# A change to a kernel

A Trainium2 kernel in raw Bass. Each change is traced through the code before it is run; then its result is given, and at the end why.

## The inputs

The reference program's inputs, by name, type and shape:

~~~text
L0_attn_a_x: float32 [16, 256, 128]
L0_attn_a_w_in: float32 [384, 128]
L0_attn_a_b_in: float32 [384]
L0_attn_a_w_out: float32 [128, 128]
L0_attn_a_b_out: float32 [128]
L0_attn_b_W_x: float32 [128, 96]
L0_attn_b_W_dt: float32 [64, 128]
L0_attn_b_b_dt: float32 [128]
L0_attn_b_A_log: float32 [128, 16]
L0_attn_b_D: float32 [128]
L0_attn_b_W_out: float32 [128, 128]
L0_attn_b_b_out: float32 [128]
L0_ffn_gate_w: float32 [128, 8]
L0_ffn_w1: float32 [8, 128, 512]
L0_ffn_w2: float32 [8, 512, 128]
~~~

## The kernel

This version passes the check below. Parts that the changes do not touch are left out, as marked.

~~~python
from contextlib import ExitStack
import concourse.bass as bass
from concourse import mybir
P = 128
F32 = mybir.dt.float32
F32R = mybir.dt.float32r
U32 = mybir.dt.uint32
I32 = mybir.dt.int32
ALU = mybir.AluOpType
ACT = mybir.ActivationFunctionType
AX = mybir.AxisListType
LN_EPS = 1e-5
SCAN_EPS = 1e-12
class Progress:
    def __init__(self, sem, events):
        self.sem, self.events, self.told = sem, events, 0
    def at(self, event, b):
# ... lines 18 to 23 stand in the diff
    def __init__(self, *parts):
        self.parts = parts
    def of(self, event):
        return next(p for p in self.parts if event in p.events)
    def at(self, event, b):
        return self.of(event).at(event, b)
    def done(self, event):
        return self.of(event).done(event)
def moe_hybrid_kernel(nc, x, wqkT, wvT, b_qk, b_v, woT, b_o, W_x, W_dt, b_dt, A_logT, D_skip, W_out, b_out2,
                      gate_w, w1, w2, out):
    NSEQ, L, D = x.shape
    T = L // P
    H = 16
    DH = D // H
    E, _, FF = w1.shape
    FC = FF // P
    R = W_dt.shape[0]
    N = A_logT.shape[0] // D
    SCALE = float(DH) ** -0.5
    assert D == P and T == 2 and FC == 4 and E == 8 and N == 16
# ... lines 44 to 59 stand in the diff
    x_v = x.rearrange("b (c p) d -> b p c d", p=P)
    out_v = out.rearrange("b (c p) d -> b p c d", p=P)
    ctx = ExitStack()
    with ctx:
        def sb(name, shape, dt=F32):
            return ctx.enter_context(nc.sbuf_tensor(name, shape, dt))
        def bank(name):
            return ctx.enter_context(nc.psum_tensor(name, [P, 512], F32))
        def sem(name):
# ... lines 69 to 77 stand in the diff
        tick = sb("tick", [P, 3])
        copy_rows = sb("copy_rows", [P, 4])
# ... lines 80 to 96 left out
        X = sb("X", [P, NSEQ, T, P])
# ... lines 98 to 122 left out
        SLOTS, REC_SLOTS = 4, 6
# ... lines 124 to 129 left out
        p_mv = sb("p_mv", [P, T, 2])
        p_lv = sb("p_lv", [P, T])
        p_rs = sb("p_rs", [P, T])
# ... lines 133 to 159 stand in the diff
        hid = sb("hid", [P, 2, FF])
# ... lines 161 to 167 stand in the diff
        sc = [bank(f"sc_bank{n}") for n in range(NSC)]
        ma = bank("mix_bank")
        mp = bank("prep_bank")
# ... lines 171 to 173 left out
        w_ring = [sem(f"w_ring{n}") for n in range(WR)]
        c_pool, c_dve, c_act = sem("const_pool"), sem("const_dve"), sem("const_act")
# ... lines 176 to 182 stand in the diff
        rounds = range(ROUNDS)
        GROUP_HALVES = range(1, 1 + HG)
# ... lines 185 to 192 left out
        def in_halves(group, v, score, later=0):
            events = []
# ... lines 195 to 224 left out
        scan_pool = Parts(Progress(sem("scan_pool"), ["uD", "xb"] + order_events(ORDER[0] + ORDER[1])),
                          Progress(sem("scan_tail_pool"), order_events(ORDER[2]) + ["yD"]))
        ROUTE = ["diff", "hot", "sum", "rec", "w", "inc", "gt", "nb", "iend", "ist", "a1", "a2", "a3", "a4", "posf", "pos", "le", "cnt", "eb"]
        prep_dve, prep_act, prep_pe, route_dve, route_act, route_pe, comb_dve = ({} for _ in range(7))
        for ly in (1, 2):
            prep_dve[ly] = Progress(sem(f"prep{ly}_dve"), ["st0", "stats0", "stats1", "xn0", "xn", "top0", "top1", "topi"])
            prep_act[ly] = Progress(sem(f"prep{ly}_act"), ["ln", "rstd", "xnT"])
            prep_pe[ly] = Progress(sem(f"prep{ly}_pe"), ["xnT", "lg"])
            route_dve[ly] = Progress(sem(f"route{ly}_dve"), ROUTE)
# ... lines 234 to 248 stand in the diff
            tail_a[b + 1 if b < FILL else FILL + 1 + 2 * (b - FILL)] = b
# ... lines 250 to 270 stand in the diff
            for progress, event, b in uses:
                if has(b):
                    eng.wait_ge(*progress.at(event, b))
                    return
        def run(phase):
            for n in range(PHASES):
                phase(n)
        last_round = [max(r for r in rounds if r % NSC == n) for n in range(NSC)]
# ... lines 279 to 284 stand in the diff
            return rings[:, SLOTS + k % REC_SLOTS]
        def quarter(k):
            return k // 4, slice((k % 4) * 512, (k % 4 + 1) * 512), range((k % 4) * 4, (k % 4) * 4 + 4)
        block = ctx.enter_context(nc.Block())
        @block.sync
# ... lines 290 to 314 stand in the diff
            for dst, src in ((wqk_s, wqkT), (wv_s, wvT), (bqk_s, b_qk), (wo_s, woT)):
                sp.dma_start(dst[:], src).then_inc(w_attn, 16)
            for dst, src in ((bv_s, b_v), (bo_s, b_o)):
                sp.dma_start(dst[:], src.partition_broadcast(P)).then_inc(w_attn, 16)
            sp.dma_start(gate_s[:], gate_w).then_inc(w_gate, 16)
            for b in range(1, NSEQ):
                sp.dma_start(X[:, b], x_v[b]).then_inc(s_xin[b], 16)
            for e in range(E):
                sp.dma_start(wcat[e][:, 0:FF], w1[e]).then_inc(w_cat, 16)
                sp.dma_start(wcat[e][:, FF:2 * FF].rearrange("f (k d) -> f k d", k=FC),
                             w2[e].rearrange("(k f) d -> f k d", f=P)).then_inc(w_cat, 16)
            sp.wait_ge(c_pool, CONSTS)
            sp.dma_start(xg_v, stage[:]).then_inc(s_zero, 16)
            sp.wait_ge(w_cat, 16 * 2 * E)
            sp.wait_ge(s_zero, 16)
            for r, (ly, g) in enumerate(RUNS):
# ... lines 331 to 343 stand in the diff
        W_SCAN = 16 * 7
        @block.gpsimd
        def _(pool):
# ... lines 347 to 350 left out
            pool.memset(ident[:], 0.0).then_inc(c_pool, 1)
            pool.memset(upto[:], 1.0).then_inc(c_pool, 1)
            pool.memset(after[:], 1.0).then_inc(c_pool, 1)
            pool.memset(ones[:], 1.0).then_inc(c_pool, 1)
# ... lines 355 to 364 stand in the diff
            pool.wait_ge(c_pool, CONSTS - 3)
            pool.affine_select(out=ident[:], in_=ident[:], compare_op=ALU.not_equal, fill=1.0, base=0,
                               pattern=[[-1, P]], channel_multiplier=1).then_inc(c_pool, 1)
            pool.affine_select(out=upto[:], in_=upto[:], compare_op=ALU.is_ge, fill=0.0, base=0,
                               pattern=[[1, P]], channel_multiplier=-1).then_inc(c_pool, 1)
            pool.affine_select(out=after[:], in_=after[:], compare_op=ALU.is_gt, fill=0.0, base=0,
                               pattern=[[-1, P]], channel_multiplier=1).then_inc(c_pool, 1)
# ... lines 372 to 413 left out
            def scan_rest(b):
                pool.wait_ge(*scan_dve.at("u", b))
                wait_latest(pool, (scan_pool, "yD", b - 1))
                pool.tensor_tensor(uD[:], u_s[:], D_s[:].unsqueeze(1).broadcast_to([P, T, P]),
                                   ALU.mult).then_inc(*scan_pool.done("uD"))
                pool.tensor_tensor(X[:, b], X[:, b], bout_s[:].unsqueeze(1).broadcast_to([P, T, P]),
                                   ALU.add).then_inc(*scan_pool.done("xb"))
            def scan_skip(b):
                pool.wait_ge(*scan_pool.at("y1", b))
                pool.tensor_tensor(y_s[:], y_s[:], uD[:], ALU.add).then_inc(*scan_pool.done("yD"))
# ... lines 424 to 448 stand in the diff
                scatter_rows(n, 0, 4)
                if n in tail_s:
                    scan_order(tail_s[n], ORDER[2][:1])
                if n in head:
                    attn_residual(head[n])
                if n in tail_s:
                    scan_order(tail_s[n], ORDER[2][1:])
                    scan_skip(tail_s[n])
                for b in final.get(n, []):
# ... lines 458 to 460 left out
                if n == 0:
                    pool.wait_ge(c_act, 1)
                    pool.tensor_scalar(Abc[:], Abc[:], -1.0, None, ALU.mult).then_inc(c_pool, 1)
                    pool.wait_ge(c_pool, CONSTS + 1)
                if n in front:
                    scan_rest(front[n])
# ... lines 467 to 477 stand in the diff
        @block.scalar
        def _(act):
            act.preload_act_table_set("natural_log_exp_and_others")
            act.wait_ge(c_pool, CONSTS)
# ... lines 482 to 489 left out
            def attn_qk(b, g):
# ... lines 491 to 493 left out
                for n in range(2):
                    last = act.activation(qk[:, g, n, :], qk_bank(g)[:, n * L:(n + 1) * L], ACT.Identity, bias=bqk_m[:, g, n:n + 1],
                                          scale=copy_rows[:, LOW_COPY[n]:LOW_COPY[n] + 1])
                last.then_inc(*attn_act.done(f"qk{g}"))
            def attn_exp(b, r):
                act.wait_ge(*attn_dve.at(f"max{r}", b))
                for c in range(T):
                    last = act.activation(sc[r % NSC][:, c * L:(c + 1) * L], sc[r % NSC][:, c * L:(c + 1) * L], ACT.Exp, bias=nmx[:, c, r:r + 1],
# ... lines 502 to 527 left out
            def scan_L(b, k):
                act.wait_ge(*scan_act.at(f"E{k}", b))
                if k >= REC_SLOTS:
                    last = k - REC_SLOTS
# ... lines 532 to 543 left out
            def scan_yT(b):
                act.wait_ge(*scan_pe.at("yT", b))
                act.activation(yTs[:], mp[:, 0:L], ACT.Copy).then_inc(*scan_act.done("yT"))
            def prep_xnT(ly, b):
                act.wait_ge(*prep_pe[ly].at("xnT", b))
# ... lines 549 to 561 stand in the diff
                o = AT_LATE if a is not None else 0
                for half in range(HALVES + 1):
                    if n == 0 and half == HALVES:
                        act.wait_ge(w_scan, W_SCAN)
                        act.activation(Abc[:], Abc[:], ACT.Exp).then_inc(c_act, 1)
# ... lines 567 to 588 left out
                    if half == 7 and ct is not None:
                        rstd(prep_act[2], prep_dve[2], ct, p_mv, p_lv, p_rs)
                    if half == 7 and n + 1 in head:
                        rstd(attn_act, attn_dve, head[n + 1], a_mv, a_lv, a_rs)
                    if half == 8 and ct is not None:
# ... lines 594 to 603 stand in the diff
                        for r in attn_rounds(half - 1):
# ... lines 605 to 607 left out
                for b in final.get(n, []):
                    act.wait_ge(*comb_dve[2].at("x", b))
                    act.dma_start(out_v[b], X[:, b]).then_inc(s_out, 16)
            run(phase)
        @block.vector
        def _(dve):
# ... lines 614 to 631 left out
            def normalise(progress, act_progress, b, mv, rs, dst, events):
                dve.wait_ge(*act_progress.at("rstd", b))
                for c in range(T):
                    dve.tensor_scalar(dst[:, c, :], X[:, b, c, :], mv[:, c, 0:1], rs[:, c:c + 1], ALU.subtract,
                                      ALU.mult).then_inc(*progress.done(events[c]))
# ... lines 637 to 641 left out
            def attn_qk(b, g):
                dve.wait_ge(*attn_act.at(f"qk{g}", b))
                for n in range(2):
                    last = dve.scalar_tensor_tensor(out=qk[:, g, n, :], in0=qk_bank(g)[:, n * L:(n + 1) * L],
# ... lines 646 to 691 left out
            def scan_inputs(b, k):
# ... lines 693 to 697 left out
                for n in states:
                    e = exp_slot(k)[:, (n % 4) * D:(n % 4 + 1) * D]
                    last = dve.scalar_tensor_tensor(out=Pw[:, c, n * D:(n + 1) * D], in0=e, scalar=bc[:, c, n:n + 1], in1=du[:, c, :], op0=ALU.mult, op1=ALU.mult)
                last.then_inc(*scan_dve.done(f"P{k}"))
            def scan_weigh(b, k):
# ... lines 703 to 705 left out
                for n in states:
                    s = slice((n % 4) * D, (n % 4 + 1) * D)
                    last = dve.scalar_tensor_tensor(out=rec_slot(k)[:, s], in0=sc[k % NSC][:, s], scalar=bc[:, c, N + n:N + n + 1],
                                                    in1=rec_slot(k)[:, s], op0=ALU.mult, op1=ALU.mult)
                last.then_inc(*scan_dve.done(f"X{k}"))
            def scan_add(b):
                dve.wait_ge(*scan_pe.at("out", b))
                dve.wait_ge(*scan_pool.at("xb", b))
                dve.tensor_tensor(X[:, b], mp[:, 0:T * P].rearrange("p (c d) -> p c d", c=T), X[:, b],
                                  ALU.add).then_inc(*scan_dve.done("x3"))
            def prep_stats(ly, b):
# ... lines 717 to 728 stand in the diff
                    dve.max(top[ly][:, q * T + c, :], mp[:, L + c * E:L + (c + 1) * E]).then_inc(*pr.done(f"top{c}"))
                dve.wait_ge(*pr.at("top1", b))
                dve.memset(tick[:, 2:3], 0.0)
                for c in range(T):
                    last = dve.max_index(topi[ly][:, q * T + c, :], top[ly][:, q * T + c, :], mp[:, L + c * E:L + (c + 1) * E])
# ... lines 734 to 761 stand in the diff
                dve.wait_ge(*ro.at("nb", g))
# ... lines 763 to 822 stand in the diff
                for half in range(HALVES + 1):
# ... lines 824 to 844 left out
                    if half == 6 and ct is not None:
                        scan_add(ct)
                        prep_stats(2, ct)
                    if half == 7 and ct is not None:
                        prep_norm(2, ct)
                    if half == 7 + o and at is not None:
# ... lines 851 to 872 stand in the diff
                        scan_weigh(c, half - 12)
# ... lines 874 to 891 left out
        def _(pe):
# ... lines 893 to 897 left out
            def transposes(dst, src, progress, event):
                for c in range(T):
                    last = pe.transpose(dst[:, c * P:(c + 1) * P], src[:, c, :], ident[:])
                last.then_inc(*progress.done(event))
# ... lines 902 to 913 left out
            def token_products(dst, srcT, w, progress, event):
                for c in range(T):
                    last = pe.matmul(dst[:, c * P:(c + 1) * P], srcT[:, c * P:(c + 1) * P], w[:], start=True, stop=True)
# ... lines 917 to 964 left out
            def scan_xdbl(b):
                pe.wait_ge(*scan_act.at("uT", b))
                pe.matmul(ma[0:R, 0:L], wx_s[:, 0:R], uT[:], start=True, stop=True)
                for c in range(T):
                    o = L + c * 2 * N
                    last = pe.matmul(ma[:, o:o + 2 * N], uT[:, c * P:(c + 1) * P], wx_s[:, R:R + 2 * N], start=True, stop=True)
# ... lines 971 to 979 left out
            def scan_sums(n, b, k):
# ... lines 981 to 992 left out
                for m, (w, v) in enumerate(products):
                    last = pe.matmul(sc[k % NSC][:], w[:], v, start=(m == 0), stop=(m == len(products) - 1))
                last.then_inc(*scan_pe.done(f"S{k}"))
            def scan_yT(n, b):
# ... lines 997 to 1001 left out
                transposes(mp, y_s, scan_pe, "yT")
            def scan_proj(b):
                pe.wait_ge(*scan_act.at("yT", b))
# ... lines 1005 to 1012 stand in the diff
                    last = pe.matmul(mp[:, L + c * E:L + (c + 1) * E], p_xnT[:, c * P:(c + 1) * P], gate_s[:], start=True, stop=True)
# ... lines 1014 to 1064 stand in the diff
                for half in range(HALVES):
                    if half == 0 and a is not None:
# ... lines 1067 to 1075 left out
                    if half == 6 and ct is not None:
                        scan_proj(ct)
# ... lines 1078 to 1080 left out
                        prep_logits(1, at)
                    if half == 8 and ct is not None:
# ... lines 1083 to 1092 stand in the diff
                    run_half(n, half)
                    if half < 3 and ct is not None:
                        scan_sums(n, ct, 5 + half)
# ... lines 1096 to 1110 left out
def kernel(**inputs):
# ... lines 1112 to 1116 left out
    D = a["L0_attn_a_x"].shape[-1]
# ... lines 1118 to 1140 left out
    for name in _DRAM:
        v = _np.ascontiguousarray(host[name])
        arrays[f"in_{name}"] = v
        args.append(nc.dram_tensor(f"in_{name}", v.shape, _mybir.dt.from_np(v.dtype), kind="ExternalInput").ap())
    shape = a["L0_attn_a_x"].shape
    args.append(nc.dram_tensor("out_0", shape, F32, kind="ExternalOutput").ap())
# ... lines 1147 to 1149 left out
~~~

## The check

Each version is built for the chip and then run in the instruction-level simulator with its race detector on. The run must end, and the outputs must be finite and agree with the reference within bounds. A version can fail by a data race, a semaphore race, a deadlock, NaN or inf, wrong values, a read of memory that it has not written, or a refusal by the build. The simulator fills memory that was never written with NaN and refuses most reads of bytes that still belong to an earlier tile.

## Change 1, to the kernel above

~~~diff
--- before.py
+++ after.py
@@ -18,6 +18,16 @@
         return self.sem, b * len(self.events) + (self.events.index(event) + 1)
     def done(self, event):
         assert self.events[self.told % len(self.events)] == event, (event, self.events[self.told % len(self.events)])
+        self.told += 1
+        return self.sem, 1
+class Runs:
+    def __init__(self, sem, events):
+        self.sem, self.events, self.told = sem, events, 0
+        self.flat = [(r, e) for r, names in enumerate(events) for e in names]
+    def at(self, event, r):
+        return self.sem, self.flat.index((r, event)) + 1
+    def done(self, event, r):
+        assert self.flat[self.told] == (r, event), (self.flat[self.told], r, event)
         self.told += 1
         return self.sem, 1
 class Parts:
@@ -44,16 +54,28 @@
     HALVES = 16
     NSC = 3
     ROUNDS = H
-    GS = 4
-    NG = NSEQ // GS
     K = 2
-    GT = GS * T
-    NSLOT = GT * K
-    NB = (NSLOT * P - E) // P + E
-    STORES = -(-NB // 4)
+    GROUPS = {1: (4, 4, 4, 4), 2: (6, 6, 3, 1)}
+    group_of = {ly: [(g, q) for g, n in enumerate(sizes) for q in range(n)] for ly, sizes in GROUPS.items()}
+    GT = {ly: T * max(sizes) for ly, sizes in GROUPS.items()}
+    GTM = max(GT.values())
+    def slots_of(ly, g):
+        return GROUPS[ly][g] * T * K
+    def blocks_of(ly, g):
+        return (slots_of(ly, g) * P - E) // P + E
+    def last_of_group(ly, b):
+        g, q = group_of[ly][b]
+        return q == GROUPS[ly][g] - 1
+    RUNS = [(1, 0), (1, 1), (1, 2), (2, 0), (1, 3), (2, 1), (2, 2), (2, 3)]
+    NBS = [blocks_of(*run) for run in RUNS]
+    FIRST = [sum(NBS[:r]) for r in range(len(RUNS))]
+    NSLOTS = [slots_of(*run) for run in RUNS]
+    NB = max(NBS)
+    STORES = [-(-n // 4) for n in NBS]
+    SEGS = sorted(set(NSLOTS))
     WR = 4
-    FILL = 2 * GS
-    CONSTS = 6 + 2 * E + 24 + 3 + 3
+    FILL = 8
+    CONSTS = 6 + 2 * E + NB + 1 + 2 * len(SEGS) + 3
     HG = 4
     LOW_COPY = (2, 1)
     CHUNKS = T * N * D // 512
@@ -69,9 +91,9 @@
             return ctx.enter_context(nc.semaphore(name))
         ident = sb("ident", [P, P])
         upto = sb("upto", [P, P])
-        seg = sb("seg", [P, E, NSLOT])
+        seg = {n: sb(f"seg{n}", [P, E, n]) for n in SEGS}
         thr = sb("thr", [P, E])
-        iotab = sb("iotab", [P, 24])
+        iotab = sb("iotab", [P, NB])
         after = sb("after", [P, P])
         ones = sb("ones", [P, P])
         iota8 = sb("iota8", [P, E])
@@ -133,27 +155,27 @@
         p_xnT = sb("p_xnT", [P, L])
         xnb, top, topi, eb, gbuf, pos, tw = ({} for _ in range(7))
         for ly in (1, 2):
-            xnb[ly] = sb(f"xnb{ly}", [P, 2, GT, P])
-            top[ly] = sb(f"top{ly}", [P, GT, 8])
-            topi[ly] = sb(f"topi{ly}", [P, GT, 8], U32)
-            eb[ly] = sb(f"eb{ly}", [P, 24], I32)
+            xnb[ly] = sb(f"xnb{ly}", [P, 2, GT[ly], P])
+            top[ly] = sb(f"top{ly}", [P, GT[ly], 8])
+            topi[ly] = sb(f"topi{ly}", [P, GT[ly], 8], U32)
+            eb[ly] = sb(f"eb{ly}", [P, NB], I32)
             gbuf[ly] = sb(f"gbuf{ly}", [P, 2, T, K, P])
-            pos[ly] = sb(f"pos{ly}", [P, 2, NSLOT], U32)
-            tw[ly] = sb(f"tw{ly}", [P, 2, GT, K])
-        tdiff = sb("tdiff", [P, GT, K])
-        texp = sb("texp", [P, GT, K])
-        tsum = sb("tsum", [P, GT])
-        trec = sb("trec", [P, GT])
-        hot = sb("hot", [P, E, NSLOT])
-        inc = sb("inc", [P, E, NSLOT])
-        rk = sb("rk", [P, E, NSLOT])
+            pos[ly] = sb(f"pos{ly}", [P, 2, GT[ly] * K], U32)
+            tw[ly] = sb(f"tw{ly}", [P, 2, GT[ly], K])
+        tdiff = sb("tdiff", [P, GTM, K])
+        texp = sb("texp", [P, GTM, K])
+        tsum = sb("tsum", [P, GTM])
+        trec = sb("trec", [P, GTM])
+        hot_b = sb("hot", [P, E * GTM * K])
+        inc_b = sb("inc", [P, E * GTM * K])
+        rk_b = sb("rk", [P, E * GTM * K])
         gt = sb("gt", [P, E, E])
         nb = sb("nb", [P, E])
         iend = sb("iend", [P, E])
         ist = sb("ist", [P, E])
-        posf = sb("posf", [P, NSLOT])
-        le = sb("le", [P, 24, E])
-        cnt = sb("cnt", [P, 24])
+        posf = sb("posf", [P, GTM * K])
+        le = sb("le", [P, NB, E])
+        cnt = sb("cnt", [P, NB])
         stage = sb("stage", [P, NB, P])
         wring = sb("wring", [P, WR, 2, FF])
         xT = sb("xT", [P, 2, P])
@@ -161,7 +183,7 @@
         eos = sb("eos", [P, 2, 4 * P])
         wcat = nc.dram_tensor("wcat", [E, P, 2 * FF], F32).ap()
         xg = nc.dram_tensor("xg", [NB * P, P], F32).ap()
-        yg = {(ly, n): nc.dram_tensor(f"yg{ly}{n}", [NB * P, P], F32).ap() for ly in (1, 2) for n in range(2)}
+        yg = {(ly, n): nc.dram_tensor(f"yg{ly}{n}", [blocks_of(ly, n) * P, P], F32).ap() for ly in (1, 2) for n in range(2)}
         xg_v = xg.rearrange("(b p) d -> p b d", p=P)
         hb = [bank("h_bank0"), bank("h_bank1")]
         eo = bank("eo_bank")
@@ -176,7 +198,7 @@
         s_xin = [sem(f"xin_loaded{n}") for n in range(NSEQ)]
         s_zero = sem("xg_zeroed")
         s_scat = sem("rows_scattered")
-        s_xg = [sem(f"stage_loaded{n}") for n in range(STORES)]
+        s_xg = [sem(f"stage_loaded{n}") for n in range(max(STORES))]
         s_yg = [sem(f"rows_stored{n}") for n in range(2)]
         s_g = {(ly, n): sem(f"gathered{ly}{n}") for ly in (1, 2) for n in range(2)}
         s_out = sem("out_stored")
@@ -234,15 +256,25 @@
             route_act[ly] = Progress(sem(f"route{ly}_act"), ["texp"])
             route_pe[ly] = Progress(sem(f"route{ly}_pe"), ["cnt"])
             comb_dve[ly] = Progress(sem(f"comb{ly}_dve"), ["k0", "x"])
-        blocks = range(NB)
-        run_pe = Progress(sem("run_pe"), ["T0"] + [e for b in blocks for e in [f"up{b}"] + ([f"T{b + 1}"] if b + 1 < NB else [])
-                                                   + ([f"dn{b - 1}"] if b else [])] + [f"dn{NB - 1}"])
-        run_act = Progress(sem("run_act"), [f"h{b}" for b in blocks])
-        run_dve = Progress(sem("run_dve"), ["xT0"] + [e for b in blocks for e in ([f"xT{b + 1}"] if b + 1 < NB else [])
-                                                      + ([f"eo{(b - 2) // 4}"] if b % 4 == 1 and b > 4 else [])] + [f"eo{STORES - 1}"])
-        RUNS = [(1, 0), (1, 1), (1, 2), (2, 0), (1, 3), (2, 1), (2, 2), (2, 3)]
-        RUN_FIRST = {(1, 0): (6, 1, 40), (1, 1): (10, 1, 60), (1, 2): (17, 1, 46), (2, 0): (20, 1, 46), (1, 3): (25, 1, 30),
-                     (2, 1): (27, 1, 30), (2, 2): (30, 1, 30), (2, 3): (34, 0, 25)}
+        run_pe = Runs(sem("run_pe"), [["T0"] + [e for b in range(n) for e in [f"up{b}"] + ([f"T{b + 1}"] if b + 1 < n else [])
+                                                + ([f"dn{b - 1}"] if b else [])] + [f"dn{n - 1}"] for n in NBS])
+        run_act = Runs(sem("run_act"), [[f"h{b}" for b in range(n)] for n in NBS])
+        run_dve = Runs(sem("run_dve"), [["xT0"] + [e for b in range(n) for e in ([f"xT{b + 1}"] if b + 1 < n else [])
+                                                   + ([f"eo{(b - 2) // 4}"] if b % 4 == 1 and b > 4 else [])] + [f"eo{s - 1}"]
+                                        for n, s in zip(NBS, STORES)])
+        def block_at(n):
+            r = max(r for r in range(len(RUNS)) if FIRST[r] <= n)
+            return r, n - FIRST[r]
+        def rows_scattered(r):
+            return 16 * sum(NSLOTS[:r + 1])
+        def stage_loads(r, j):
+            return 16 * sum(1 for s in STORES[:r + 1] if j < s)
+        def stores_done(r, j):
+            return 16 * (sum(len(range(j % 2, s, 2)) for s in STORES[:r]) + j // 2 + 1)
+        def all_stored(r, parity):
+            return 16 * sum(len(range(parity, s, 2)) for s in STORES[:r + 1])
+        RUN_FIRST = {(1, 0): (6, 1, 40), (1, 1): (10, 1, 60), (1, 2): (17, 1, 60), (2, 0): (22, 1, 46), (1, 3): (25, 1, 30),
+                     (2, 1): (30, 1, 31), (2, 2): (33, 0, 21), (2, 3): (34, 4, 13)}
         head, tail_a, front, tail_s, final = ({} for _ in range(5))
         for b in range(NSEQ):
             head[b if b < FILL else FILL + 2 * (b - FILL)] = b
@@ -250,21 +282,21 @@
             f = FILL + 1 + 2 * b if b < FILL else 3 * FILL + (b - FILL)
             front[f] = b
             tail_s[f + 1] = b
-        for g, n in enumerate(([23, 24, 25, 26], [29, 30, 31, 31], [32, 33, 33, 33], [36, 36, 36, 36])):
-            for q in range(GS):
-                final.setdefault(n[q], []).append(GS * g + q)
-        PHASES = 37
+        for b, n in enumerate((26, 27, 28, 29, 30, 31, 32, 32, 33, 33, 33, 33, 35, 35, 35, 35)):
+            final.setdefault(n, []).append(b)
+        PHASES = 36
         def run_events(n, half):
             events = []
             for r, run in enumerate(RUNS):
                 p, h, halves = RUN_FIRST[run]
                 k = (n - p) * HALVES + half - h
-                events += [(r, e) for e in range(NB + 2) if e * (halves - 1) // (NB + 1) == k]
+                events += [(r, e) for e in range(NBS[r] + 2) if e * (halves - 1) // (NBS[r] + 1) == k]
             return events
         def scatter_of(n):
-            return [(ly, b // GS) for ly, at in ((1, tail_a), (2, tail_s)) for b in [at.get(n - 1)] if b is not None and b % GS == GS - 1]
+            return [(ly, group_of[ly][b][0]) for ly, at in ((1, tail_a), (2, tail_s)) for b in [at.get(n - 1)]
+                    if b is not None and last_of_group(ly, b)]
         def mp_free_after(ly, b):
-            return (route_dve[ly], "a2", b // GS) if b % GS == GS - 1 else (prep_dve[ly], "topi", b)
+            return (route_dve[ly], "a2", group_of[ly][b][0]) if last_of_group(ly, b) else (prep_dve[ly], "topi", b)
         def has(b):
             return not isinstance(b, int) or 0 <= b < NSEQ
         def wait_latest(eng, *uses):
@@ -279,6 +311,8 @@
         last_chunk = [max(k for k in chunks if k % NSC == n) for n in range(NSC)]
         def qk_bank(g):
             return (ma, mp)[g % 2]
+        def by_expert(t, ly, g):
+            return t[:, 0:E * slots_of(ly, g)].rearrange("p (e j) -> p e j", e=E)
         def exp_slot(k):
             return rings[:, k % SLOTS]
         def rec_slot(k):
@@ -290,25 +324,26 @@
         def _(sp):
             def load_block_weights(r, b):
                 ly = RUNS[r][0]
-                n = r * NB + b
+                n = FIRST[r] + b
                 if n >= WR:
-                    sp.wait_ge(*run_pe.at(f"dn{(n - WR) % NB}", (n - WR) // NB))
+                    before, at = block_at(n - WR)
+                    sp.wait_ge(*run_pe.at(f"dn{at}", before))
                 e = sp.value_load(eb[ly][0:1, b:b + 1], min_val=0, max_val=E - 1)
                 sp.dma_start(wring[:, n % WR].rearrange("p a f -> p (a f)"),
                              wcat[bass.ds(e, 1)].rearrange("o p f -> p (o f)")).then_inc(w_ring[n % WR], 16)
             def load_stage(r, j):
                 if j == 0:
-                    sp.wait_ge(s_scat, 16 * NSLOT * (r + 1))
+                    sp.wait_ge(s_scat, rows_scattered(r))
                     if r:
-                        sp.wait_ge(*run_pe.at(f"T{NB - 1}", r - 1))
-                n = slice(4 * j, min(4 * j + 4, NB))
+                        sp.wait_ge(*run_pe.at(f"T{NBS[r - 1] - 1}", r - 1))
+                n = slice(4 * j, min(4 * j + 4, NBS[r]))
                 sp.dma_start(stage[:, n], xg_v[:, n]).then_inc(s_xg[j], 16)
             def store_rows(r, j):
                 ly, g = RUNS[r]
                 if j == 0 and g >= 2:
-                    sp.wait_ge(*comb_dve[ly].at("x", GS * (g - 2) + GS - 1))
+                    sp.wait_ge(*comb_dve[ly].at("x", sum(GROUPS[ly][:g - 1]) - 1))
                 sp.wait_ge(*run_dve.at(f"eo{j}", r))
-                n = min(4, NB - 4 * j)
+                n = min(4, NBS[r] - 4 * j)
                 sp.dma_start(yg[ly, g % 2].rearrange("(b p) d -> p b d", p=P)[:, 4 * j:4 * j + n],
                              eos[:, j % 2, 0:n * P].rearrange("p (b d) -> p b d", d=P)).then_inc(s_yg[j % 2], 16)
             sp.dma_start(X[:, 0], x_v[0]).then_inc(s_xin[0], 16)
@@ -331,13 +366,13 @@
                 sp.wait_ge(*route_dve[ly].at("eb", g))
                 for b in range(WR):
                     load_block_weights(r, b)
-                for j in range(STORES):
+                for j in range(STORES[r]):
                     load_stage(r, j)
-                for b in range(WR, NB):
+                for b in range(WR, NBS[r]):
                     load_block_weights(r, b)
                     if b % 4 == 3 and b >= 7:
                         store_rows(r, (b - 7) // 4)
-                for j in range((NB - 8) // 4 + 1, STORES):
+                for j in range((NBS[r] - 8) // 4 + 1, STORES[r]):
                     store_rows(r, j)
             sp.wait_ge(s_out, 16 * NSEQ)
         W_ATTN = 16 * 6
@@ -355,10 +390,11 @@
             for e in range(E):
                 pool.memset(iota8[:, e:e + 1], float(e)).then_inc(c_pool, 1)
                 pool.memset(thr[:, e:e + 1], float(P * e)).then_inc(c_pool, 1)
-            for b in range(24):
+            for b in range(NB):
                 pool.memset(iotab[:, b:b + 1], float(b)).then_inc(c_pool, 1)
-            pool.memset(seg[:, :, 0:1], 0.0).then_inc(c_pool, 1)
-            pool.memset(seg[:, :, 1:], 1.0).then_inc(c_pool, 1)
+            for n in SEGS:
+                pool.memset(seg[n][:, :, 0:1], 0.0).then_inc(c_pool, 1)
+                pool.memset(seg[n][:, :, 1:], 1.0).then_inc(c_pool, 1)
             pool.memset(stage[:], 0.0).then_inc(c_pool, 1)
             pool.memset(ln_eps[:], LN_EPS).then_inc(c_pool, 1)
             pool.memset(scan_eps[:], SCAN_EPS).then_inc(c_pool, 1)
@@ -424,25 +460,27 @@
             def scatter_rows(n, first, last):
                 for ly, g in scatter_of(n):
                     r = RUNS.index((ly, g))
+                    if last is None:
+                        last = NSLOTS[r]
                     if first == 0:
                         pool.wait_ge(*route_dve[ly].at("pos", g))
                         if r:
-                            for j in range(STORES):
-                                pool.wait_ge(s_xg[j], 16 * r)
+                            for j in range(STORES[r - 1]):
+                                pool.wait_ge(s_xg[j], stage_loads(r - 1, j))
                         else:
                             pool.wait_ge(s_zero, 16)
-                    for m in range(first, last):
+                    for m in range(first, min(last, NSLOTS[r])):
                         pool.indirect_dma_start(xg, bass.IndirectOffsetOnAxis(ap=pos[ly][:, g % 2, m:m + 1], axis=0),
                                                 xnb[ly][:, g % 2, m // K], None).then_inc(s_scat, 16)
             def gather_rows(ly, b):
-                g = b // GS
+                g, q = group_of[ly][b]
                 r = RUNS.index((ly, g))
                 for n in range(2):
-                    pool.wait_ge(s_yg[n], 16 * (STORES // 2) * (r + 1))
+                    pool.wait_ge(s_yg[n], all_stored(r, n))
                 wait_latest(pool, (comb_dve[ly], "x", b - 2))
                 for c in range(T):
                     for k in range(K):
-                        n = ((b % GS) * T + c) * K + k
+                        n = (q * T + c) * K + k
                         pool.indirect_dma_start(gbuf[ly][:, b % 2, c, k], None, yg[ly, g % 2],
                                                 bass.IndirectOffsetOnAxis(ap=pos[ly][:, g % 2, n:n + 1], axis=0)).then_inc(s_g[ly, b % 2], 16)
             def phase(n):
@@ -467,11 +505,11 @@
                     scatter_rows(n, 4, 8)
                     for k in chunks:
                         scan_exponents(front[n], k)
-                        scatter_rows(n, 8 + k, 9 + k)
+                        scatter_rows(n, 8 + 2 * k, 10 + 2 * k)
                     for k in (1, 2, 3):
                         scan_sum(front[n], k)
                 else:
-                    scatter_rows(n, 4, NSLOT)
+                    scatter_rows(n, 4, None)
                 if n + 1 in front and n < FILL + 1:
                     gather_rows(1, front[n + 1])
             run(phase)
@@ -549,13 +587,14 @@
                 act.activation(p_xnT[:], mp[:, 0:L], ACT.Copy).then_inc(*prep_act[ly].done("xnT"))
             def route_exp(ly, g):
                 act.wait_ge(*route_dve[ly].at("diff", g))
-                act.activation(texp[:], tdiff[:], ACT.Exp).then_inc(*route_act[ly].done("texp"))
+                n = GROUPS[ly][g] * T
+                act.activation(texp[:, 0:n], tdiff[:, 0:n], ACT.Exp).then_inc(*route_act[ly].done("texp"))
             def hidden(r, b):
                 act.wait_ge(*run_pe.at(f"up{b}", r))
-                act.activation(hid[:, b % 2], hb[b % 2][:], ACT.Relu).then_inc(*run_act.done(f"h{b}"))
+                act.activation(hid[:, b % 2], hb[b % 2][:], ACT.Relu).then_inc(*run_act.done(f"h{b}", r))
             def run_half(n, half):
                 for r, e in run_events(n, half):
-                    if 1 <= e <= NB:
+                    if 1 <= e <= NBS[r]:
                         hidden(r, e - 1)
             def phase(n):
                 a, at, c, ct = (m.get(n) for m in (head, tail_a, front, tail_s))
@@ -594,10 +633,10 @@
                         prep_xnT(2, ct)
                     if half == 8 and c is not None:
                         scan_R(c)
-                    if half == 9 + o and at is not None and at % GS == GS - 1:
-                        route_exp(1, at // GS)
-                    if half == 11 and ct is not None and ct % GS == GS - 1:
-                        route_exp(2, ct // GS)
+                    if half == 9 + o and at is not None and last_of_group(1, at):
+                        route_exp(1, group_of[1][at][0])
+                    if half == 11 and ct is not None and last_of_group(2, ct):
+                        route_exp(2, group_of[2][ct][0])
                     if 9 <= half and c is not None:
                         scan_exps(c, half - 9)
                     if a is not None:
@@ -717,12 +756,12 @@
                 dve.wait_ge(*(attn_dve.at("x1", b) if ly == 1 else scan_dve.at("x3", b)))
                 stats(prep_dve[ly], b, p_st, p_mv)
             def prep_norm(ly, b):
-                g, q = b // GS, b % GS
+                g, q = group_of[ly][b]
                 if q == 0 and g >= 2:
-                    dve.wait_ge(s_scat, 16 * NSLOT * (RUNS.index((ly, g - 2)) + 1))
-                normalise(prep_dve[ly], prep_act[ly], b, p_mv, p_rs, xnb[ly][:, b // GS % 2, q * T:(q + 1) * T], ("xn0", "xn"))
+                    dve.wait_ge(s_scat, rows_scattered(RUNS.index((ly, g - 2))))
+                normalise(prep_dve[ly], prep_act[ly], b, p_mv, p_rs, xnb[ly][:, g % 2, q * T:(q + 1) * T], ("xn0", "xn"))
             def prep_top(ly, b):
-                pr, q = prep_dve[ly], b % GS
+                pr, q = prep_dve[ly], group_of[ly][b][1]
                 dve.wait_ge(*prep_pe[ly].at("lg", b))
                 dve.memset(tick[:, 1:2], 0.0)
                 for c in range(T):
@@ -734,28 +773,34 @@
                 last.then_inc(*pr.done("topi"))
             def route_hot(ly, g):
                 ro = route_dve[ly]
-                dve.wait_ge(*prep_dve[ly].at("topi", GS * g + GS - 1))
-                dve.tensor_tensor(tdiff[:], top[ly][:, :, 0:K], top[ly][:, :, 0:1].broadcast_to([P, GT, K]),
+                dve.wait_ge(*prep_dve[ly].at("topi", sum(GROUPS[ly][:g + 1]) - 1))
+                n = GROUPS[ly][g] * T
+                dve.tensor_tensor(tdiff[:, 0:n], top[ly][:, 0:n, 0:K], top[ly][:, 0:n, 0:1].broadcast_to([P, n, K]),
                                   ALU.subtract).then_inc(*ro.done("diff"))
-                dve.tensor_tensor(hot[:].rearrange("p e (c k) -> p e c k", k=K), topi[ly][:, :, 0:K].unsqueeze(1).broadcast_to([P, E, GT, K]),
-                                  iota8[:].unsqueeze(2).unsqueeze(3).broadcast_to([P, E, GT, K]), ALU.is_equal).then_inc(*ro.done("hot"))
+                dve.tensor_tensor(by_expert(hot_b, ly, g).rearrange("p e (c k) -> p e c k", k=K),
+                                  topi[ly][:, 0:n, 0:K].unsqueeze(1).broadcast_to([P, E, n, K]),
+                                  iota8[:].unsqueeze(2).unsqueeze(3).broadcast_to([P, E, n, K]), ALU.is_equal).then_inc(*ro.done("hot"))
             def route_weights(ly, g):
                 ro = route_dve[ly]
                 dve.wait_ge(*route_act[ly].at("texp", g))
-                dve.tensor_reduce(tsum[:], texp[:], AX.X, ALU.add).then_inc(*ro.done("sum"))
+                n = GROUPS[ly][g] * T
+                dve.tensor_reduce(tsum[:, 0:n], texp[:, 0:n], AX.X, ALU.add).then_inc(*ro.done("sum"))
                 dve.wait_ge(*ro.at("sum", g))
-                dve.reciprocal(trec[:], tsum[:]).then_inc(*ro.done("rec"))
+                dve.reciprocal(trec[:, 0:n], tsum[:, 0:n]).then_inc(*ro.done("rec"))
                 dve.wait_ge(*ro.at("rec", g))
-                dve.tensor_tensor(tw[ly][:, g % 2], texp[:], trec[:].unsqueeze(2).broadcast_to([P, GT, K]), ALU.mult).then_inc(*ro.done("w"))
+                dve.tensor_tensor(tw[ly][:, g % 2, 0:n], texp[:, 0:n], trec[:, 0:n].unsqueeze(2).broadcast_to([P, n, K]),
+                                  ALU.mult).then_inc(*ro.done("w"))
             def route_slots(ly, g):
                 ro = route_dve[ly]
-                n = E * NSLOT
+                w = slots_of(ly, g)
+                n = E * w
                 pre, tot = (mp[:, o:o + n].rearrange("p (e j) -> p e j", e=E) for o in (0, n))
+                inc, rk = by_expert(inc_b, ly, g), by_expert(rk_b, ly, g)
                 dve.wait_ge(*route_pe[ly].at("cnt", g))
-                dve.tensor_tensor_scan(inc[:].rearrange("p e j -> p (e j)"), seg[:].rearrange("p e j -> p (e j)"), mp[:, n:2 * n],
+                dve.tensor_tensor_scan(inc_b[:, 0:n], seg[w][:].rearrange("p e j -> p (e j)"), mp[:, n:2 * n],
                                        0.0, ALU.mult, ALU.add).then_inc(*ro.done("inc"))
                 dve.wait_ge(*ro.at("inc", g))
-                dve.tensor_tensor(gt[:], inc[:, :, NSLOT - 1:NSLOT].broadcast_to([P, E, E]), thr[:].unsqueeze(1).broadcast_to([P, E, E]),
+                dve.tensor_tensor(gt[:], inc[:, :, w - 1:w].broadcast_to([P, E, E]), thr[:].unsqueeze(1).broadcast_to([P, E, E]),
                                   ALU.is_gt).then_inc(*ro.done("gt"))
                 dve.wait_ge(*ro.at("gt", g))
                 dve.tensor_reduce(nb[:], gt[:], AX.X, ALU.add).then_inc(*ro.done("nb"))
@@ -763,60 +808,60 @@
                 dve.tensor_tensor_scan(iend[:], ones[:, 0:E], nb[:], 0.0, ALU.mult, ALU.add).then_inc(*ro.done("iend"))
                 dve.wait_ge(*ro.at("iend", g))
                 dve.tensor_tensor(ist[:], iend[:], nb[:], ALU.subtract).then_inc(*ro.done("ist"))
-                dve.tensor_tensor(rk[:], tot, inc[:], ALU.subtract).then_inc(*ro.done("a1"))
+                dve.tensor_tensor(rk, tot, inc, ALU.subtract).then_inc(*ro.done("a1"))
                 dve.wait_ge(*ro.at("a1", g))
-                dve.tensor_tensor(rk[:], pre, rk[:], ALU.subtract).then_inc(*ro.done("a2"))
+                dve.tensor_tensor(rk, pre, rk, ALU.subtract).then_inc(*ro.done("a2"))
                 dve.wait_ge(*ro.at("a2", g))
-                dve.scalar_tensor_tensor(out=rk[:], in0=ist[:].unsqueeze(2).broadcast_to([P, E, NSLOT]), scalar=float(P), in1=rk[:],
+                dve.scalar_tensor_tensor(out=rk, in0=ist[:].unsqueeze(2).broadcast_to([P, E, w]), scalar=float(P), in1=rk,
                                          op0=ALU.mult, op1=ALU.add).then_inc(*ro.done("a3"))
             def route_rows(ly, g):
                 ro = route_dve[ly]
+                w = slots_of(ly, g)
+                hot, rk = by_expert(hot_b, ly, g), by_expert(rk_b, ly, g)
                 dve.wait_ge(*ro.at("a3", g))
-                dve.tensor_tensor(rk[:], rk[:], hot[:], ALU.mult).then_inc(*ro.done("a4"))
+                dve.tensor_tensor(rk, rk, hot, ALU.mult).then_inc(*ro.done("a4"))
                 dve.wait_ge(*ro.at("a4", g))
-                dve.tensor_reduce(posf[:], rk[:].rearrange("p e j -> p j e"), AX.X, ALU.add).then_inc(*ro.done("posf"))
+                dve.tensor_reduce(posf[:, 0:w], rk.rearrange("p e j -> p j e"), AX.X, ALU.add).then_inc(*ro.done("posf"))
                 dve.wait_ge(*ro.at("posf", g))
-                dve.tensor_scalar(pos[ly][:, g % 2], posf[:], -1.0, None, ALU.add).then_inc(*ro.done("pos"))
-                dve.tensor_tensor(le[:], iend[:].unsqueeze(1).broadcast_to([P, 24, E]), iotab[:].unsqueeze(2).broadcast_to([P, 24, E]),
+                dve.tensor_scalar(pos[ly][:, g % 2, 0:w], posf[:, 0:w], -1.0, None, ALU.add).then_inc(*ro.done("pos"))
+                dve.tensor_tensor(le[:], iend[:].unsqueeze(1).broadcast_to([P, NB, E]), iotab[:].unsqueeze(2).broadcast_to([P, NB, E]),
                                   ALU.is_le).then_inc(*ro.done("le"))
                 dve.wait_ge(*ro.at("le", g))
                 dve.tensor_reduce(cnt[:], le[:], AX.X, ALU.add).then_inc(*ro.done("cnt"))
                 dve.wait_ge(*ro.at("cnt", g))
                 if g:
-                    dve.wait_ge(*run_pe.at(f"dn{NB - 1}", RUNS.index((ly, g - 1))))
+                    r = RUNS.index((ly, g - 1))
+                    dve.wait_ge(*run_pe.at(f"dn{NBS[r] - 1}", r))
                 dve.tensor_scalar(eb[ly][:], cnt[:], float(E - 1), None, ALU.min).then_inc(*ro.done("eb"))
             def combine(ly, b):
-                cd, g = comb_dve[ly], b // GS
+                cd, (g, q) = comb_dve[ly], group_of[ly][b]
                 dve.wait_ge(s_g[ly, b % 2], 16 * T * K * (b // 2 + 1))
                 dve.wait_ge(*(attn_dve.at("x1", b) if ly == 1 else scan_dve.at("x3", b)))
                 for k in range(K):
                     if k:
                         dve.wait_ge(*cd.at("k0", b))
                     for c in range(T):
-                        last = dve.scalar_tensor_tensor(out=X[:, b, c], in0=gbuf[ly][:, b % 2, c, k], scalar=tw[ly][:, g % 2, (b % GS) * T + c, k:k + 1],
+                        last = dve.scalar_tensor_tensor(out=X[:, b, c], in0=gbuf[ly][:, b % 2, c, k], scalar=tw[ly][:, g % 2, q * T + c, k:k + 1],
                                                         in1=X[:, b, c], op0=ALU.mult, op1=ALU.add)
                     last.then_inc(*cd.done("k0" if k == 0 else "x"))
             def block_xT(r, b):
                 dve.wait_ge(*run_pe.at(f"T{b}", r))
-                dve.tensor_copy(xT[:, b % 2], hb[b % 2][:, 0:P]).then_inc(*run_dve.done(f"xT{b}"))
+                dve.tensor_copy(xT[:, b % 2], hb[b % 2][:, 0:P]).then_inc(*run_dve.done(f"xT{b}", r))
             def block_out(r, j):
-                b = min(4 * j + 3, NB - 1)
+                b = min(4 * j + 3, NBS[r] - 1)
                 dve.wait_ge(*run_pe.at(f"dn{b}", r))
-                if j < 2:
-                    if r:
-                        dve.wait_ge(s_yg[j % 2], 16 * (STORES // 2) * r)
-                else:
-                    dve.wait_ge(s_yg[j % 2], 16 * ((STORES // 2) * r + j // 2))
+                if r or j >= 2:
+                    dve.wait_ge(s_yg[j % 2], stores_done(r, j) - 16)
                 n = (b - 4 * j + 1) * P
-                dve.tensor_copy(eos[:, j % 2, 0:n], eo[:, 0:n]).then_inc(*run_dve.done(f"eo{j}"))
+                dve.tensor_copy(eos[:, j % 2, 0:n], eo[:, 0:n]).then_inc(*run_dve.done(f"eo{j}", r))
             def run_half(n, half):
                 for r, e in run_events(n, half):
-                    if e < NB:
+                    if e < NBS[r]:
                         block_xT(r, e)
                     if e % 4 == 2 and e > 5:
                         block_out(r, (e - 3) // 4)
-                    if e == NB + 1:
-                        block_out(r, STORES - 1)
+                    if e == NBS[r] + 1:
+                        block_out(r, STORES[r] - 1)
             def phase(n):
                 a, at, c, ct = (m.get(n) for m in (head, tail_a, front, tail_s))
                 o = AT_LATE if a is not None else 0
@@ -851,22 +896,22 @@
                         prep_top(1, at)
                     if half == 7 and n + 1 in head:
                         attn_norm(head[n + 1])
-                    if half == 8 + o and at is not None and at % GS == GS - 1:
-                        route_hot(1, at // GS)
+                    if half == 8 + o and at is not None and last_of_group(1, at):
+                        route_hot(1, group_of[1][at][0])
                     if half == 9 and ct is not None:
                         prep_top(2, ct)
-                    if half == 10 + o and at is not None and at % GS == GS - 1:
-                        route_weights(1, at // GS)
-                        route_slots(1, at // GS)
-                    if half == 11 + o and at is not None and at % GS == GS - 1:
-                        route_rows(1, at // GS)
-                    if half == 10 and ct is not None and ct % GS == GS - 1:
-                        route_hot(2, ct // GS)
-                    if half == 12 and ct is not None and ct % GS == GS - 1:
-                        route_weights(2, ct // GS)
-                        route_slots(2, ct // GS)
-                    if half == 13 and ct is not None and ct % GS == GS - 1:
-                        route_rows(2, ct // GS)
+                    if half == 10 + o and at is not None and last_of_group(1, at):
+                        route_weights(1, group_of[1][at][0])
+                        route_slots(1, group_of[1][at][0])
+                    if half == 11 + o and at is not None and last_of_group(1, at):
+                        route_rows(1, group_of[1][at][0])
+                    if half == 10 and ct is not None and last_of_group(2, ct):
+                        route_hot(2, group_of[2][ct][0])
+                    if half == 12 and ct is not None and last_of_group(2, ct):
+                        route_weights(2, group_of[2][ct][0])
+                        route_slots(2, group_of[2][ct][0])
+                    if half == 13 and ct is not None and last_of_group(2, ct):
+                        route_rows(2, group_of[2][ct][0])
                     if half == 8 and c is not None:
                         scan_du(c)
                     if 12 <= half < HALVES and c is not None:
@@ -1005,8 +1050,8 @@
                 token_products(mp, yTs, wout_s, scan_pe, "out")
             def prep_xnT(ly, b):
                 pe.wait_ge(*prep_dve[ly].at("xn", b))
-                q = b % GS
-                transposes(mp, xnb[ly][:, b // GS % 2, q * T:(q + 1) * T], prep_pe[ly], "xnT")
+                g, q = group_of[ly][b]
+                transposes(mp, xnb[ly][:, g % 2, q * T:(q + 1) * T], prep_pe[ly], "xnT")
             def prep_logits(ly, b):
                 pe.wait_ge(*prep_act[ly].at("xnT", b))
                 for c in range(T):
@@ -1014,51 +1059,52 @@
                 last.then_inc(*prep_pe[ly].done("lg"))
             def route_counts(ly, g):
                 pe.wait_ge(*route_dve[ly].at("hot", g))
-                n = E * NSLOT
-                h = hot[:].rearrange("p e j -> p (e j)")
+                n = E * slots_of(ly, g)
+                h = hot_b[:, 0:n]
                 pe.matmul(mp[:, 0:n], upto[:], h, start=True, stop=True)
                 pe.matmul(mp[:, n:2 * n], ones[:], h, start=True, stop=True).then_inc(*route_pe[ly].done("cnt"))
             def block_T(r, b):
                 if b % 4 == 0:
-                    pe.wait_ge(s_xg[b // 4], 16 * (r + 1))
+                    pe.wait_ge(s_xg[b // 4], stage_loads(r, b // 4))
                 if b >= 2:
                     pe.wait_ge(*run_act.at(f"h{b - 2}", r))
                 elif r:
-                    pe.wait_ge(*run_act.at(f"h{NB - 2 + (b + NB) % 2}", r - 1))
-                pe.transpose(hb[b % 2][:, 0:P], stage[:, b], ident[:]).then_inc(*run_pe.done(f"T{b}"))
+                    last = NBS[r - 1]
+                    pe.wait_ge(*run_act.at(f"h{last - 2 + (b + last) % 2}", r - 1))
+                pe.transpose(hb[b % 2][:, 0:P], stage[:, b], ident[:]).then_inc(*run_pe.done(f"T{b}", r))
             def block_up(r, b):
-                n = r * NB + b
+                n = FIRST[r] + b
                 pe.wait_ge(*run_dve.at(f"xT{b}", r))
                 pe.wait_ge(w_ring[n % WR], 16 * (n // WR + 1))
                 for k in range(FC):
                     f = slice(k * P, (k + 1) * P)
                     last = pe.matmul(hb[b % 2][:, f], wring[:, n % WR, 0, f], xT[:, b % 2], start=True, stop=True)
-                last.then_inc(*run_pe.done(f"up{b}"))
+                last.then_inc(*run_pe.done(f"up{b}", r))
             def block_down(r, b):
-                n = r * NB + b
+                n = FIRST[r] + b
                 pe.wait_ge(*run_act.at(f"h{b}", r))
                 if b % 4 == 0:
                     if b:
                         pe.wait_ge(*run_dve.at(f"eo{b // 4 - 1}", r))
                     elif r:
-                        pe.wait_ge(*run_dve.at(f"eo{STORES - 1}", r - 1))
+                        pe.wait_ge(*run_dve.at(f"eo{STORES[r - 1] - 1}", r - 1))
                 o = (b % 4) * P
                 for k in range(FC):
                     f = slice(k * P, (k + 1) * P)
                     last = pe.matmul(eo[:, o:o + P], hid[:, b % 2, f], wring[:, n % WR, 1, f], start=(k == 0), stop=(k == FC - 1))
-                last.then_inc(*run_pe.done(f"dn{b}"))
+                last.then_inc(*run_pe.done(f"dn{b}", r))
             def run_half(n, half):
                 for r, e in run_events(n, half):
                     if e == 0:
                         block_T(r, 0)
-                    elif e <= NB:
+                    elif e <= NBS[r]:
                         block_up(r, e - 1)
-                        if e < NB:
+                        if e < NBS[r]:
                             block_T(r, e)
                         if e > 1:
                             block_down(r, e - 2)
                     else:
-                        block_down(r, NB - 1)
+                        block_down(r, NBS[r] - 1)
             def phase(n):
                 a, at, c, ct = (m.get(n) for m in (head, tail_a, front, tail_s))
                 o = AT_LATE if a is not None else 0
@@ -1083,10 +1129,10 @@
                         prep_xnT(2, ct)
                     if half == 9 and ct is not None:
                         prep_logits(2, ct)
-                    if half == 9 + o and at is not None and at % GS == GS - 1:
-                        route_counts(1, at // GS)
-                    if half == 11 and ct is not None and ct % GS == GS - 1:
-                        route_counts(2, ct // GS)
+                    if half == 9 + o and at is not None and last_of_group(1, at):
+                        route_counts(1, group_of[1][at][0])
+                    if half == 11 and ct is not None and last_of_group(2, ct):
+                        route_counts(2, group_of[2][ct][0])
                     if a is not None:
                         for r in attn_rounds(half):
                             attn_score(n, a, r)
~~~

### Trace

1. The diff, hunk by hunk.
 - `Runs`: a counter with a list of events per run.
 - Constants: layer 2 groups become (6, 6, 3, 1). NBS, FIRST, NSLOTS and STORES are per run, SEGS holds the distinct NSLOTS; CONSTS and FILL change form.
 - SBUF: `seg` dict, `iotab`, xnb/top/topi/eb/pos/tw, the routing scratch, `le`, `cnt`, and `stage` (through NB).
 - DRAM and semaphores: `xg` (through NB) and `yg` sizes; the `s_xg` count.
 - Run counters, helper sums, RUN_FIRST, final, PHASES = 36, `run_events`, `scatter_of`, `mp_free_after`.
 - SP: weight loads, stage loads, stores.
 - Pool: constants, scatter, gather.
 - ACT: `route_exp`, `hidden`.
 - DVE: prep, route, combine, block functions.
 - PE: prep, route_counts, block functions.
 - Phase conditions on all three.

2. Sizes. Slots are 4 per sequence, and `(slots*128 - 8)//128 + 8` is slots + 7. In RUNS order NSLOTS = 16,16,16,24,16,24,12,4; NBS = 23,23,23,31,23,31,19,11; STORES = 6,6,6,8,6,8,5,3. NB = 31 and SEGS = 4,12,16,24.

3. Constants. CONSTS = 6+16+31+1+8+3 = 65. Increments: 4 memsets, 16 for iota8/thr, 31 for iotab, 8 for seg, 3 for stage and eps, making 62 = CONSTS-3; the three selects make 65. Closed.

4. PSUM `mp`. For 24 slots n = 192, so `route_counts` writes columns 0 to 383, now over the logits at 256 to 271. Are logits overwritten while still read? PE waits for "hot", and DVE issues hot after `prep_dve[ly].at("topi", ...)`, the last logits read. The next writer goes by `mp_free_after`, which names "a2", the last read of pre and tot. 384 columns fit one 512-column bank. Closed.

5. Space. Growth is about 4 KiB in stage, 4 KiB in xnb[2] and some 3 KiB in the rest. The total cannot be formed because many buffers are left out.

6. DRAM. `yg` for layer 2 has 31 blocks at each parity, and groups 2 and 3 need 19 and 11. `xg` has 31 blocks, zeroed from all of `stage`. In bounds. `thr` still has eight thresholds up to 896, so an expert with more than 1024 of a six-sequence group's 1536 tokens would get too few blocks. The mean is 384, so this depends on data and is unlikely.

7. Stage loads. `stage_loads(r, j)` counts only the runs that have a load j. Run 4 uses j = 0..5; run 5 uses j = 6 for the second time and waits 32. Pool before run 7 waits for run 6's five loads, and run 5's j = 5..7 were waited for before run 6. Closed.

8. Stores. Run 6 has stores 0..4, and the last uses eos slot 0. Run 7's eo0 waits `stores_done(7,0) - 16`, the sum over runs 0..6 at parity 0, which includes that store. One store per parity is in flight, since each copy waits for the one before. SP tail loops: NBS 11 leaves j = 1,2; 19 leaves 3,4; 31 leaves 6,7. Complete.

9. Event order. For NBS = 19, DVE issues eo0..eo3 at e = 6,10,14,18 and eo4 at e = 20, as listed. For 31, eo6 comes at e = 30 and eo7 at e = 32. For 11, eo1 at e = 10 and eo2 at e = 12. The asserts hold provided runs do not interleave. In global halves (16·phase + half) the runs span 97-136, 161-220, 273-332, 353-398, 401-430, 481-511, 528-548, 548-560. Runs 6 and 7 share half 548, where run 6's e = 20 precedes run 7's e = 0 because `run_events` goes through runs in order. Closed. Half 560 is phase 35, half 0, inside PHASES = 36.

10. PE bank parity. All NBS are odd: last = 19 and b = 0 gives h18, b = 1 gives h17. These have the parities of hb[0] and hb[1]. Closed.

11. Do the routes precede their runs? tail_s for b = 5, 11, 14, 15 is 20, 28, 31, 32 (f = 19, 27, 30, 31, plus 1). Scatters fall in phases 21, 29, 32, 33; runs start in 22, 30, 33, 34. That direction is fine.

12. The other direction: `route_rows` makes DVE wait on the previous run of the layer, `dve.wait_ge(*run_pe.at(f"dn{NBS[r] - 1}", r))` with `r = RUNS.index((ly, g - 1))`. Was that run issued by then?
 - (2,1): b = 11, phase 28, half 13, half 461. It waits for run (2,0), which ends at 398. Closed.
 - (2,2): b = 14, phase 31, half 13, half 509. It waits for dn30 of run (2,1), whose e = 32 is at half 511. DVE's own xT30 is e = 30: 30·30//32 = 28, half 509, the same half. Whether DVE calls `run_half` before or after `route_rows` within a half is in lines left out, so this one stays open.
 - (2,3): b = 15, phase 32, half 13, half 525. It waits for dn18 of run (2,2), r = 6. RUN_FIRST gives `(2, 2): (33, 0, 21)`, so that run starts at half 528 and its dn18 is at 548.

13. Follow (2,3). In phase 32, `last_of_group(2, 15)` is true: group_of[2][15] = (3, 0) and 0 == 1 - 1. So `if half == 13 and ct is not None and last_of_group(2, ct): route_rows(2, ...)` runs with g = 3, and `if g:` is taken. DVE stops there. PE can do dn18 only after up18, and `block_up` waits `run_dve.at(f"xT{b}", r)` for each block. Those copies, xT0 included, are issued by the same DVE program in phase 33 and after, behind the blocked wait. run_pe for run 6 cannot pass T0, so dn18 never comes. The Trainium skill's overview says each engine has its own instruction stream, so no other engine can issue DVE's xT0.

14. Could another increment satisfy the wait? `Runs.at` gives index + 1 in the flat list. Only PE's `done` adds to run_pe, in that list's order, and run 7's events come after. No. In the kernel before, run (2,2) ran from half 481 to 510, before 525; moving it to phase 33 reversed the order.

15. Remaining places. The `store_rows` waits for (2,2) and (2,3) name combine 5 (final phase 31) and 11 (phase 33), ahead of those runs. `eb` for one-group runs, `wring` by FIRST and `block_at`, and gather's `all_stored` are consistent. No race was found.

16. Weighing. The threshold limit depends on data, and the space total is unknown. The DVE wait at phase 32, half 13 depends on DVE's own instructions in phase 33 and is stuck on every schedule. The case at phase 31 may stop it earlier, in the same way. The forecast is a hang: the run stops with DVE, PE and SP waiting.

Verdict before the run: it deadlocks (chance of passing: 3 in 100).

### Result

The version deadlocked.

~~~text
DeadlockException: Deadlock detected!
simulate(): machine quiescent with 24 timeline(s) still parked — deadlock:
  Core 0: DVE waits for PE, PE waits for DVE.
  Core 0: DVE is stuck at I-11847 (TensorScalarPtr, kernel.py:835): run_pe (Sem175) is 458 and must be >= 462. PE I-16427 (Matmult, kernel.py:1094) would add 1, but comes 3 instructions after I-16424, where PE is stuck; 93 more instructions would add to it.
  Core 0: PE is stuck at I-16424 (Matmult, kernel.py:1094): run_dve (Sem177) is 191 and must be >= 193. DVE I-11860 (TensorCopy, kernel.py:849) would add 1, but comes 10 instructions after I-11847, where DVE is stuck; 40 more instructions would add to it.
  Core 0: PL is stuck at I-4633 (EventSemaphore, 
~~~

## Trying a fix

The message, cut in its PL line, stops DVE at run_pe 458 of 462. A run of n blocks adds 3n, so 462 is dn30 of run (2,1): this is step 12's open wait, in `route_rows(2, 2)`. PE needs run_dve 193, eo6; DVE stands at 191, before xT30. The new `RUN_FIRST` and `GROUPS` lines set it off; (2,3) has the same fault, by step 13. The wait protects the single `eb` row from SP's reads, so two rows and a wait for group g - 2 supply the order and keep the schedule. The same slip: route (2,3), in phase 32, rewrites the `pos` and `tw` entries of sequence 6, whose `final` phase is also 32, likely after the halves. Three rows cure that.

~~~diff
--- before.py
+++ after.py
@@ -159,8 +159,8 @@
             top[ly] = sb(f"top{ly}", [P, GT[ly], 8])
             topi[ly] = sb(f"topi{ly}", [P, GT[ly], 8], U32)
-            eb[ly] = sb(f"eb{ly}", [P, NB], I32)
+            eb[ly] = sb(f"eb{ly}", [P, 2, NB], I32)
             gbuf[ly] = sb(f"gbuf{ly}", [P, 2, T, K, P])
-            pos[ly] = sb(f"pos{ly}", [P, 2, GT[ly] * K], U32)
-            tw[ly] = sb(f"tw{ly}", [P, 2, GT[ly], K])
+            pos[ly] = sb(f"pos{ly}", [P, 3, GT[ly] * K], U32)
+            tw[ly] = sb(f"tw{ly}", [P, 3, GT[ly], K])
         tdiff = sb("tdiff", [P, GTM, K])
         texp = sb("texp", [P, GTM, K])
@@ -324,10 +324,10 @@
         def _(sp):
             def load_block_weights(r, b):
-                ly = RUNS[r][0]
+                ly, g = RUNS[r]
                 n = FIRST[r] + b
                 if n >= WR:
                     before, at = block_at(n - WR)
                     sp.wait_ge(*run_pe.at(f"dn{at}", before))
-                e = sp.value_load(eb[ly][0:1, b:b + 1], min_val=0, max_val=E - 1)
+                e = sp.value_load(eb[ly][0:1, g % 2, b:b + 1], min_val=0, max_val=E - 1)
                 sp.dma_start(wring[:, n % WR].rearrange("p a f -> p (a f)"),
                              wcat[bass.ds(e, 1)].rearrange("o p f -> p (o f)")).then_inc(w_ring[n % WR], 16)
@@ -471,5 +471,5 @@
                             pool.wait_ge(s_zero, 16)
                     for m in range(first, min(last, NSLOTS[r])):
-                        pool.indirect_dma_start(xg, bass.IndirectOffsetOnAxis(ap=pos[ly][:, g % 2, m:m + 1], axis=0),
+                        pool.indirect_dma_start(xg, bass.IndirectOffsetOnAxis(ap=pos[ly][:, g % 3, m:m + 1], axis=0),
                                                 xnb[ly][:, g % 2, m // K], None).then_inc(s_scat, 16)
             def gather_rows(ly, b):
@@ -483,5 +483,5 @@
                         n = (q * T + c) * K + k
                         pool.indirect_dma_start(gbuf[ly][:, b % 2, c, k], None, yg[ly, g % 2],
-                                                bass.IndirectOffsetOnAxis(ap=pos[ly][:, g % 2, n:n + 1], axis=0)).then_inc(s_g[ly, b % 2], 16)
+                                                bass.IndirectOffsetOnAxis(ap=pos[ly][:, g % 3, n:n + 1], axis=0)).then_inc(s_g[ly, b % 2], 16)
             def phase(n):
                 scatter_rows(n, 0, 4)
@@ -789,5 +789,5 @@
                 dve.reciprocal(trec[:, 0:n], tsum[:, 0:n]).then_inc(*ro.done("rec"))
                 dve.wait_ge(*ro.at("rec", g))
-                dve.tensor_tensor(tw[ly][:, g % 2, 0:n], texp[:, 0:n], trec[:, 0:n].unsqueeze(2).broadcast_to([P, n, K]),
+                dve.tensor_tensor(tw[ly][:, g % 3, 0:n], texp[:, 0:n], trec[:, 0:n].unsqueeze(2).broadcast_to([P, n, K]),
                                   ALU.mult).then_inc(*ro.done("w"))
             def route_slots(ly, g):
@@ -824,5 +824,5 @@
                 dve.tensor_reduce(posf[:, 0:w], rk.rearrange("p e j -> p j e"), AX.X, ALU.add).then_inc(*ro.done("posf"))
                 dve.wait_ge(*ro.at("posf", g))
-                dve.tensor_scalar(pos[ly][:, g % 2, 0:w], posf[:, 0:w], -1.0, None, ALU.add).then_inc(*ro.done("pos"))
+                dve.tensor_scalar(pos[ly][:, g % 3, 0:w], posf[:, 0:w], -1.0, None, ALU.add).then_inc(*ro.done("pos"))
                 dve.tensor_tensor(le[:], iend[:].unsqueeze(1).broadcast_to([P, NB, E]), iotab[:].unsqueeze(2).broadcast_to([P, NB, E]),
                                   ALU.is_le).then_inc(*ro.done("le"))
@@ -830,8 +830,8 @@
                 dve.tensor_reduce(cnt[:], le[:], AX.X, ALU.add).then_inc(*ro.done("cnt"))
                 dve.wait_ge(*ro.at("cnt", g))
-                if g:
-                    r = RUNS.index((ly, g - 1))
+                if g >= 2:
+                    r = RUNS.index((ly, g - 2))
                     dve.wait_ge(*run_pe.at(f"dn{NBS[r] - 1}", r))
-                dve.tensor_scalar(eb[ly][:], cnt[:], float(E - 1), None, ALU.min).then_inc(*ro.done("eb"))
+                dve.tensor_scalar(eb[ly][:, g % 2], cnt[:], float(E - 1), None, ALU.min).then_inc(*ro.done("eb"))
             def combine(ly, b):
                 cd, (g, q) = comb_dve[ly], group_of[ly][b]
@@ -842,5 +842,5 @@
                         dve.wait_ge(*cd.at("k0", b))
                     for c in range(T):
-                        last = dve.scalar_tensor_tensor(out=X[:, b, c], in0=gbuf[ly][:, b % 2, c, k], scalar=tw[ly][:, g % 2, q * T + c, k:k + 1],
+                        last = dve.scalar_tensor_tensor(out=X[:, b, c], in0=gbuf[ly][:, b % 2, c, k], scalar=tw[ly][:, g % 3, q * T + c, k:k + 1],
                                                         in1=X[:, b, c], op0=ALU.mult, op1=ALU.add)
                     last.then_inc(*cd.done("k0" if k == 0 else "x"))
~~~

Route (2,2) now waits for run (2,0), over by half 398, and route (2,3) at half 525 for run (2,1), whose last events are issued at half 511. SP keeps its own `eb` row. With three rows, (2,3) reuses only entries of sequence 0, combined in phase 26. The rows add 568 bytes per partition against an unknown total. A fault behind the hang, or an expert above 1024 tokens, remains possible, but the printed counts close, so a pass is likelier. Chance of passing: 77 in 100.

The patched version passed the check.

The run confirms that the hang is gone; it was not run on a chip. The patch cures the fault and gives up only SBUF space. The `pos` and `tw` rows are not "the same slip": that would be an overwrite before the last read, not a circular wait. "likely after the halves" guesses at left-out lines, and no run tested those hunks alone. "SP keeps its own `eb` row" holds only between neighbouring groups: groups g and g - 2 share one, hence the wait.

## Why change 1 failed

The deciding rule, from code and message: an in-order engine must not wait for an event that needs its own later instruction. The passing kernel had this wait too, but group (2,2) waited at half 461, while `xT22` and `eo4` came at half 459, so PE could finish `dn22`. A chip would hang too: the Trainium skill (PSUM page) calls VectorE's queue strict FIFO.

The trace in hindsight. The class and the waiting line were right, but the instance was the other one. Step 13 rested on (2,3) at half 525; the message shows (2,2) at half 509, which step 12 left open because the order of `run_half` and `route_rows` is left out. The result settles it: the wait comes first. Step 13's own hang is sound in the code but was not run.

The trace did not check that group 3, with n = 2, rewrites rows 0 and 1 of `tw[ly][:, g % 2]` in phase 32, half 12, and the first four entries of the matching `pos` row in half 13. Within group 1 only sequence 6 reads those, and its `final` phase is 32 too; whether its combine comes first is in lines left out, and it was not run. The patched version takes these rows by g % 3, so group 3 reuses those of group 0, whose last `final` phase is 31.

To carry over. When group sizes or run start phases change, work out for every cross-engine wait the half where it is issued and the half of the waiting engine's own last instruction that the awaited event needs; the latter must come earlier in that engine's program.
